# Re-phased software pipeline for the butterfly FFN chunks on TensorE, ScalarE and VectorE

A Trainium2 kernel in raw Bass, reviewed for correctness before it was run.

## The reference

~~~python
import numpy as np
import jax
import jax.numpy as jnp
def _softmax(x, axis=-1):
    return jax.nn.softmax(x, axis=axis)
def _gelu(x):
    return jax.nn.gelu(x, approximate=True)
def _silu(x):
    return jax.nn.silu(x)
def _sigmoid(x):
    return jax.nn.sigmoid(x)
def _layernorm(x, axis=-1, eps=1e-05):
    m = jnp.mean(x, axis=axis, keepdims=True)
    v = jnp.var(x, axis=axis, keepdims=True)
    return (x - m) / jnp.sqrt(v + eps)
def _scatter_add(tgt, idx, src, axis=0):
    return tgt.at[idx].add(src)
def _segment_sum(src, seg, n):
    return jax.ops.segment_sum(src, seg, n)
kernel_name = 'mk_seq_postln_d1_jaxref_r8_0b10b1'
def setup_inputs(seed: int=0):
    np.random.seed(seed)
    _w = jnp.asarray
    def _L0_attn_setup():
        import jax, jax.numpy as jnp
        import numpy as np
        DIM = 128
        HEADS = 16
        DIM_HEAD = 64
        key = jax.random.key(seed)
        ks = jax.random.split(key, 6)
        inner = HEADS * DIM_HEAD
        s = lambda fan_in: 1.0 / np.sqrt(fan_in)
        return {'x': jax.random.normal(ks[0], (4, 512, DIM), dtype=jnp.float32), 'W_qkv': jax.random.normal(ks[1], (DIM, inner * 3), dtype=jnp.float32) * s(DIM), 'W_f': jax.random.normal(ks[2], (DIM_HEAD, DIM_HEAD), dtype=jnp.float32) * s(DIM_HEAD), 'b_f': jax.random.normal(ks[3], (DIM_HEAD,), dtype=jnp.float32) * 0.01, 'W_out': jax.random.normal(ks[4], (inner, DIM), dtype=jnp.float32) * s(inner), 'b_out': jax.random.normal(ks[5], (DIM,), dtype=jnp.float32) * 0.01}
    _L0_attn_in = _L0_attn_setup()
    def _L0_ffn_setup():
        import jax, jax.numpy as jnp
        import numpy as np
        D_MODEL = 128
        EXPANSION = 4
        D_HIDDEN = D_MODEL * EXPANSION
        NUM_STAGES = int(np.log2(D_HIDDEN))
        def butterfly(y, weights, dim):
            lead = y.shape[:-1]
            for stage in range(weights.shape[0]):
                s = 2 ** stage
                nb = dim // (2 * s)
                yr = y.reshape(*lead, nb, 2, s)
                a = yr[..., 0, :]
                b = yr[..., 1, :]
                w = weights[stage].reshape(nb, s, 2, 2)
                na = w[..., 0, 0] * a + w[..., 0, 1] * b
                nb2 = w[..., 1, 0] * a + w[..., 1, 1] * b
                y = jnp.stack([na, nb2], axis=-2).reshape(*lead, dim)
            return y
        key = jax.random.key(seed)
        ks = jax.random.split(key, 6)
        B, S = (4, 256)
        x = jax.random.normal(ks[0], (B, S, D_MODEL), jnp.float32)
        W_exp = jax.random.normal(ks[1], (D_MODEL, D_HIDDEN), jnp.float32) * 0.02
        b_exp = jnp.zeros((D_HIDDEN,), jnp.float32)
        up_weights = jax.random.normal(ks[2], (NUM_STAGES, D_HIDDEN // 2, 2, 2), jnp.float32) * 0.02
        up_bias = jnp.zeros((D_HIDDEN,), jnp.float32)
        down_weights = jax.random.normal(ks[3], (NUM_STAGES, D_HIDDEN // 2, 2, 2), jnp.float32) * 0.02
        W_con = jax.random.normal(ks[4], (D_HIDDEN, D_MODEL), jnp.float32) * 0.02
        b_con = jnp.zeros((D_MODEL,), jnp.float32)
        down_bias = jnp.zeros((D_MODEL,), jnp.float32)
        return dict(x=x, W_exp=W_exp, b_exp=b_exp, up_weights=up_weights, up_bias=up_bias, down_weights=down_weights, W_con=W_con, b_con=b_con, down_bias=down_bias)
    _L0_ffn_in = _L0_ffn_setup()
    _d = {'L0_attn_x': _L0_attn_in['x'], 'L0_attn_W_qkv': _L0_attn_in['W_qkv'], 'L0_attn_W_f': _L0_attn_in['W_f'], 'L0_attn_b_f': _L0_attn_in['b_f'], 'L0_attn_W_out': _L0_attn_in['W_out'], 'L0_attn_b_out': _L0_attn_in['b_out'], 'L0_ffn_W_exp': _L0_ffn_in['W_exp'], 'L0_ffn_b_exp': _L0_ffn_in['b_exp'], 'L0_ffn_up_weights': _L0_ffn_in['up_weights'], 'L0_ffn_up_bias': _L0_ffn_in['up_bias'], 'L0_ffn_down_weights': _L0_ffn_in['down_weights'], 'L0_ffn_W_con': _L0_ffn_in['W_con'], 'L0_ffn_b_con': _L0_ffn_in['b_con'], 'L0_ffn_down_bias': _L0_ffn_in['down_bias']}
    _x0 = _d['L0_attn_x']
    _d['L0_attn_x'] = jax.random.normal(jax.random.fold_in(jax.random.key(seed), 1), (4, 1024, 128), dtype=_x0.dtype)
    del _x0
    return _d
def reference(L0_attn_x, L0_attn_W_qkv, L0_attn_W_f, L0_attn_b_f, L0_attn_W_out, L0_attn_b_out, L0_ffn_W_exp, L0_ffn_b_exp, L0_ffn_up_weights, L0_ffn_up_bias, L0_ffn_down_weights, L0_ffn_W_con, L0_ffn_b_con, L0_ffn_down_bias):
    def _L0_attn_ref(x, W_qkv, W_f, b_f, W_out, b_out):
        import jax, jax.numpy as jnp
        import numpy as np
        DIM = 128
        HEADS = 16
        DIM_HEAD = 64
        B, N, C = x.shape
        H, D = (HEADS, DIM_HEAD)
        qkv = x @ W_qkv
        q, k, v = jnp.split(qkv, 3, axis=-1)
        reshape = lambda t: t.reshape(B, N, H, D).transpose(0, 2, 1, 3)
        q, k, v = (reshape(q), reshape(k), reshape(v))
        fmap = lambda t: jax.nn.relu(t @ W_f + b_f)
        q = fmap(q)
        k = fmap(k)
        kv = jnp.einsum('bhnd,bhne->bhde', k, v)
        out = jnp.einsum('bhnd,bhde->bhne', q, kv)
        k_sum = k.sum(axis=2)
        normalizer = jnp.einsum('bhnd,bhd->bhn', q, k_sum)
        out = out / (normalizer[..., None] + 1e-06)
        out = out.transpose(0, 2, 1, 3).reshape(B, N, H * D)
        return out @ W_out + b_out
    def _L0_ffn_ref(x, W_exp, b_exp, up_weights, up_bias, down_weights, W_con, b_con, down_bias):
        import jax, jax.numpy as jnp
        import numpy as np
        D_MODEL = 128
        EXPANSION = 4
        D_HIDDEN = D_MODEL * EXPANSION
        NUM_STAGES = int(np.log2(D_HIDDEN))
        def butterfly(y, weights, dim):
            lead = y.shape[:-1]
            for stage in range(weights.shape[0]):
                s = 2 ** stage
                nb = dim // (2 * s)
                yr = y.reshape(*lead, nb, 2, s)
                a = yr[..., 0, :]
                b = yr[..., 1, :]
                w = weights[stage].reshape(nb, s, 2, 2)
                na = w[..., 0, 0] * a + w[..., 0, 1] * b
                nb2 = w[..., 1, 0] * a + w[..., 1, 1] * b
                y = jnp.stack([na, nb2], axis=-2).reshape(*lead, dim)
            return y
        h = jnp.einsum('bsd,dh->bsh', x, W_exp) + b_exp
        h = butterfly(h, up_weights, D_HIDDEN)
        h = jax.nn.gelu(h + up_bias, approximate=False)
        h = butterfly(h, down_weights, D_HIDDEN)
        y = jnp.einsum('bsh,hd->bsd', h, W_con) + b_con
        return y + down_bias
    x = L0_attn_x
    x = _layernorm(x + _L0_attn_ref(x, L0_attn_W_qkv, L0_attn_W_f, L0_attn_b_f, L0_attn_W_out, L0_attn_b_out), axis=-1)
    x = _layernorm(x + _L0_ffn_ref(x, L0_ffn_W_exp, L0_ffn_b_exp, L0_ffn_up_weights, L0_ffn_up_bias, L0_ffn_down_weights, L0_ffn_W_con, L0_ffn_b_con, L0_ffn_down_bias), axis=-1)
    return x
_drawn_inputs = setup_inputs
def setup_inputs(seed=0):
    import zlib
    import numpy as np
    out = dict(_drawn_inputs(seed))
    spreads = {'L0_ffn_b_exp': (0.0, 0.1),
     'L0_ffn_up_bias': (0.0, 0.1),
     'L0_ffn_b_con': (0.0, 0.1),
     'L0_ffn_down_bias': (0.0, 0.1)}
    factors = {'L0_attn_b_f': 8.0, 'L0_attn_b_out': 4.83}
    for name, (base, spread) in spreads.items():
        noise = np.random.default_rng([zlib.crc32(name.encode()), seed]).standard_normal(out[name].shape)
        drawn = base * np.exp(spread * noise) if base else spread * noise
        out[name] = jnp.asarray(drawn.astype(out[name].dtype))
    for name, factor in factors.items():
        out[name] = (out[name] * factor).astype(out[name].dtype)
    return out
~~~

## The kernel before

This version passed the check below.

Parts that the change does not touch are left out, as marked.

~~~python
import concourse.bass as bass
from concourse import mybir
from contextlib import ExitStack
def postln_linear_attention_butterfly_ffn_kernel(
    nc: bass.Bass,
    x: bass.AP,
    W_qkv: bass.AP,
    W_f: bass.AP,
    b_f: bass.AP,
    W_out: bass.AP,
    b_out: bass.AP,
    W_exp: bass.AP,
    b_exp: bass.AP,
    up_weights: bass.AP,
    up_bias: bass.AP,
    down_weights: bass.AP,
    W_con: bass.AP,
    b_con: bass.AP,
    down_bias: bass.AP,
    out: bass.AP,
):
    fp32 = mybir.dt.float32
    fp32r = mybir.dt.float32r
    ALU = mybir.AluOpType
    ACT = mybir.ActivationFunctionType
    BATCH, N, C = x.shape
    D = W_f.shape[0]
    HD = W_out.shape[0]
    HID = W_exp.shape[1]
    STAGES = up_weights.shape[0]
    PAIRS = HD // 128
    TILES = N // 128
    CH = 512
    CHUNKS = N // CH
    STEPS = CHUNKS * PAIRS
    QUADS = CH // 128
    HT = HID // 128
    ALLCH = BATCH * CHUNKS
    SUMS = TILES - 1
    NORM_EPS = 1e-6
    LN_EPS = 1e-5
# ... lines 42 to 44 left out
    with ctx:
        def sb(name, shape, dt=fp32):
            return ctx.enter_context(nc.sbuf_tensor(name, shape, dt))
        def pb(name, shape):
            return ctx.enter_context(nc.psum_tensor(name, shape, fp32))
        def sem(name):
            return ctx.enter_context(nc.semaphore(name))
# ... lines 52 to 120 left out
        COEF = 4 * (HID // 2)
        COEFS = 2
# ... lines 123 to 208 left out
        s_wdl = sem("wdn_lo")
        s_fxh = sem("ffn_x_hi")
        s_fxl = sem("ffn_x_lo")
        s_h = sem("hidden_projected")
        s_g = sem("hidden_gelu")
# ... lines 214 to 226 left out
        LO_DVE = sum(lo_on_dve(a) for a in range(STEPS))
        LO_POOL = STEPS - LO_DVE
        def wait_qn_lo(eng, b, a):
            if lo_on_dve(a):
                eng.wait_ge(s_qnld, b * LO_DVE + sum(lo_on_dve(i) for i in range(a + 1)))
            else:
                eng.wait_ge(s_qnlp, b * LO_POOL + sum(not lo_on_dve(i) for i in range(a + 1)))
        SLOTS = TILES + 3
        block = ctx.enter_context(nc.Block())
        @block.sync
        def _(sp):
# ... lines 238 to 251 left out
            def load_coef(n):
                if n >= COEFS:
                    m = n - COEFS
                    if m < STAGES:
                        sp.wait_ge(s_up, 3 * (m + 1))
                        sp.wait_ge(s_ub, 3 * (m + 1))
                    else:
                        sp.wait_ge(s_dn, 3 * (m - STAGES + 1))
                w, stage = (up_weights, n) if n < STAGES else (down_weights, 2 * STAGES - 1 - n)
                row = w[stage, :, :, :].rearrange("(o k) i j -> o (k i j)", o=1)
                sp.dma_start(coef[:, n % COEFS, :], row.to_broadcast([128, COEF])).then_inc(s_coef[n % COEFS], 16)
# ... lines 263 to 278 left out
            sp.dma_start(x_res[:, :, :], xs_view[BATCH - 1, :, :, :]).then_inc(s_xres, 16)
            for c in range(ALLCH):
                sp.wait_ge(s_yo, c + 1)
                sp.dma_start(out_view[c, :, :, :], y_out[:, c % 2, :, :]).then_inc(s_out[c % 2], 16)
            for r in range(2):
                sp.wait_ge(s_out[r], 16 * (ALLCH // 2))
        @block.gpsimd
        def _(pool):
# ... lines 287 to 332 left out
            def k_sum(b, s):
# ... lines 334 to 336 left out
                if s == 1:
                    if not isinstance(b, int):
                        pool.wait_ge(s_kcol, b)
                    g.tensor_tensor(k_total[:, :], k[:, 0, :], k[:, 1, :], ALU.add).then_inc(s_ks, 1)
                else:
                    pool.wait_ge(s_ks, b * SUMS + s - 1)
                    g.tensor_tensor(k_total[:, :], k_total[:, :], k[:, s % 2, :], ALU.add).then_inc(s_ks, 1)
# ... lines 344 to 373 left out
            with pool.Fori(0, BATCH - 1) as b:
                slots(b, True)
            slots(BATCH - 1, False)
            def hidden_lo(c, r):
# ... lines 378 to 383 left out
            hidden_lo(0, 0)
            with pool.Fori(0, ALLCH // 2 - 1) as i:
                for r in range(2):
                    hidden_lo(2 * i + r + 1, 1 - r)
                    rstd_out(2 * i + r, r)
            hidden_lo(ALLCH - 1, 1)
            rstd_out(ALLCH - 2, 0)
            rstd_out(ALLCH - 1, 1)
        @block.tensor
        def _(pe):
            t = nc.tensor
            def product(dst, pairs, start, stop):
                for n, (lhsT, rhs) in enumerate(pairs):
                    last = t.matmul(dst, lhsT, rhs, start=start and n == 0, stop=stop and n == len(pairs) - 1)
                return last
            def split(dst, lhs, rhs, start=True, stop=True):
                (lh, ll), (rh, rl) = lhs, rhs
                return product(dst, [(lh, rh), (lh, rl), (ll, rh)], start, stop)
            banks = [pz[:, 0:CH], pz[:, CH:], pa[:, 0:CH], pa[:, CH:], pq[:, 0:CH], pq[:, CH:]]
            ORDER = [2, 3, 0, 1, 4, 5]
# ... lines 404 to 411 left out
            for n, (grp, dst) in enumerate([(2, pc[:, :]), (3, pd[:, :]), (0, pz[:, 0:CH]), (1, pz[:, CH:])]):
                if n % 2 == 0:
                    pe.wait_ge(s_wTa, n // 2 + 1)
                else:
                    pe.wait_ge(s_wTd, n // 2 + 1)
                for i in range(4):
                    col = (grp * 4 + i) * 128
                    last = t.matmul(dst[:, i * 128:(i + 1) * 128], wT[:, col:col + 128], wf_diag[:, :],
                                    start=True, stop=True)
                last.then_inc(s_fold, 1)
            def transpose_x(n):
# ... lines 423 to 434 left out
            for n, dst in enumerate([pq[:, 0:CH], pq[:, CH:], pc[:, :], pd[:, :]]):
                for i in range(2):
                    pair = 2 * n + i
                    col = 2 * HD + pair * 128
                    last = t.matmul(dst[:, i * 256:(i + 1) * 256], wT[:, col:col + 128],
                                    wout_diag[:, pair, :, :].rearrange("p h c -> p (h c)"), start=True, stop=True)
                last.then_inc(s_fold, 1)
            def project_k(b, s, half):
                if s == 0:
                    pe.wait_ge(s_xTh, b + 1)
                    pe.wait_ge(s_xTl, b + 1)
                else:
                    pe.wait_ge(s_kb, b * 2 * TILES + 2 * (s - 1) + half + 1)
                tok = slice(s * 128, (s + 1) * 128)
# ... lines 449 to 467 left out
            def ksum(b):
                pe.wait_ge(s_ks, SUMS * (b + 1))
                for p in range(PAIRS):
                    last = t.matmul(pc[:, p:p + 1], k_total[:, p * 128:(p + 1) * 128], ones[:, :],
                                    start=True, stop=True)
                last.then_inc(s_kcol, 1)
            def head_maps(b):
                pe.wait_ge(s_kx, b + 1)
                pe.wait_ge(s_q, STEPS * (b + 1))
                for p in range(PAIRS):
                    for h in range(2):
                        last = t.matmul(pq[h * D:(h + 1) * D, p * 128:(p + 1) * 128],
                                        kx[:, (2 * p + h) * D:(2 * p + h + 1) * D], vo[:, 2 * p + h, :],
                                        start=True, stop=True)
                last.then_inc(s_m, 1)
            def norms(b):
# ... lines 484 to 492 left out
            def spread(b, a):
                c, p = a // PAIRS, a % PAIRS
                if a < 2:
                    pe.wait_ge(s_rp, b + 1)
                    pe.wait_ge(s_ml, b + 1)
                else:
                    pe.wait_ge(s_qn, b * STEPS + a - 1)
                j, n = 2 * c + p // 4, p % 4
                sel = select[:, j, 2 * n:2 * n + 2, :].rearrange("p h m -> p (h m)")
                t.matmul(pq[:, (a % 2) * CH:(a % 2 + 1) * CH], sel, recip_parts[:, :],
                         start=True, stop=True).then_inc(s_rb, 1)
            def add_attn(b, a):
                c, p = a // PAIRS, a % PAIRS
# ... lines 506 to 543 left out
            for s in range(TILES + 2):
                if 2 <= s:
                    add_kx(0, s - 2)
                if s < TILES:
                    project_k(0, s, 0)
                    project_k(0, s, 1)
            pe.wait_ge(s_voa, 2)
            pe.wait_ge(s_vod, 2)
            pe.wait_ge(s_kb, 2 * TILES)
            for i in range(STEPS):
                project_q(0, i)
            pe.wait_ge(s_wffn, 48)
            for i in range(HT):
                last = t.transpose(pd[:, i * 128:(i + 1) * 128], wcon_raw[:, i, :], ident[:, :])
            last.then_inc(s_wct, 1)
            pe.wait_ge(s_wcc, 1)
            with t.Fori(0, BATCH - 1) as b:
                pe.wait_ge(s_kx, b + 1)
                transpose_x(b + 1)
                ksum(b)
                head_maps(b)
                norms(b)
                slots(b, True)
                pe.wait_ge(s_kb, (b + 2) * 2 * TILES)
                pe.wait_ge(s_qn, (b + 1) * STEPS)
                for i in range(STEPS):
                    project_q(b + 1, i)
                    if i == 0:
                        transpose_x1(CHUNKS * b)
                    if i == 4:
                        pe.wait_ge(s_x1c, CHUNKS * b + 1)
                        transpose_attn(CHUNKS * b + 1)
                    if i == 14:
                        transpose_x1(CHUNKS * b + 1)
                pe.wait_ge(s_x1c, CHUNKS * b + 2)
            last_b = BATCH - 1
            ksum(last_b)
            head_maps(last_b)
            norms(last_b)
            slots(last_b, False)
            transpose_x1(CHUNKS * last_b)
            pe.wait_ge(s_x1c, CHUNKS * last_b + 1)
            transpose_attn(CHUNKS * last_b + 1)
            pe.wait_ge(s_ub, 3 * STAGES)
            for i in range(HT):
                last = t.matmul(pz[:, i:i + 1], y_bias[:, i * 128:(i + 1) * 128], ones[0:1, :],
                                start=True, stop=True)
            last.then_inc(s_bT, 1)
            pe.wait_ge(s_dn, 3 * STAGES)
            for i in range(HT):
                last = t.transpose(pz[:, CH + i * 128:CH + (i + 1) * 128], y_dn[:, i * 128:(i + 1) * 128], ident[:, :])
            last.then_inc(s_wdt, 1)
            transpose_x1(CHUNKS * last_b + 1)
            pe.wait_ge(s_bc, 2)
            pe.wait_ge(s_wdl, 1)
            pe.wait_ge(s_wuh, 1)
            pe.wait_ge(s_wul, 1)
            def up(c, r, first=False):
                pe.wait_ge(s_fxh, c + 1)
                pe.wait_ge(s_fxl, c + 1)
                for i in range(HT):
                    if not first:
                        pe.wait_ge(s_g, HT * (c - 1) + i + 1)
                    cols = slice(i * 128, (i + 1) * 128)
                    tok = slice(r * CH, (r + 1) * CH)
                    split(ring[i], (wup_h[:, cols], wup_l[:, cols]), (xT_h[:, tok], xT_l[:, tok])).then_inc(s_h, 1)
            def down(c, r, first=False):
                if not first:
                    pe.wait_ge(s_y, c - 1)
                for i in range(HT):
                    if i % 2 == 0:
                        pe.wait_ge(s_gl, 2 * c + i // 2 + 1)
                    last = split(pa[:, r * CH:(r + 1) * CH], (wdn_h[:, i, :], wdn_l[:, i, :]),
                                 (hid_h[r][:, i, :], hid_l[r][:, i, :]), i == 0, i == HT - 1)
                last.then_inc(s_dp, 1)
            def transpose_y(c, r, first=False):
                pe.wait_ge(s_y, c + 1)
                if not first:
                    pe.wait_ge(s_yo, c - 1)
                for i in range(QUADS):
                    last = t.transpose([pc, pd][r][:, i * 128:(i + 1) * 128], yT[r][:, i * 128:(i + 1) * 128],
                                       ident[:, :])
                last.then_inc(s_yt, 1)
            up(0, 0, first=True)
            pe.wait_ge(s_x1c, ALLCH)
            up(1, 1)
            down(0, 0, first=True)
            up(2, 0)
            transpose_y(0, 0, first=True)
            down(1, 1, first=True)
            with t.Fori(1, ALLCH // 2 - 1) as i:
                for r in range(2):
                    up(2 * i + r + 1, 1 - r)
                    transpose_y(2 * i + r - 1, 1 - r)
                    down(2 * i + r, r)
            up(ALLCH - 1, 1)
            transpose_y(ALLCH - 3, 1)
            down(ALLCH - 2, 0)
            transpose_y(ALLCH - 2, 0)
            down(ALLCH - 1, 1)
            transpose_y(ALLCH - 1, 1)
        @block.scalar
        def _(act):
            a_ = nc.scalar
            act.wait_ge(s_wfz, 1)
            for h in range(2):
                act.dma_start(wf_diag[h * D:(h + 1) * D, h * D:(h + 1) * D], W_f).then_inc(s_wf, 16)
                act.dma_start(bf_col[h * D:(h + 1) * D, :], b_f.rearrange("(p o) -> p o", o=1)).then_inc(s_bias, 16)
            act.dma_start(bf_row[:, :], b_f.rearrange("(o n) -> o n", o=1).to_broadcast([128, D])).then_inc(s_bias, 16)
            act.dma_start(bout_col[:, :], b_out.rearrange("(p o) -> p o", o=1)).then_inc(s_bias, 16)
            act.dma_start(bcon_col[:, :], b_con.rearrange("(p o) -> p o", o=1)).then_inc(s_bias, 16)
            act.dma_start(bdn_raw[:, :], down_bias.rearrange("(p o) -> p o", o=1)).then_inc(s_bias, 16)
            for i in range(HT):
                act.dma_start(bup_raw[:, i:i + 1],
                              up_bias[i * 128:(i + 1) * 128].rearrange("(p o) -> p o", o=1)).then_inc(s_bias, 16)
            def hi(dst, src, done):
                a_.activation(dst, src, ACT.Copy).then_inc(done, 1)
            for n, grp in [(0, 2), (2, 0), (4, 4)]:
                act.wait_ge(s_wT, n + 1)
                bank = [pz[:, 0:CH], None, pa[:, 0:CH], None, pq[:, 0:CH]][n]
                a_.activation(wT[:, grp * CH:(grp + 1) * CH], bank, ACT.Copy).then_inc(s_wTa, 1)
            act.wait_ge(s_fold, 1)
            hi(wk_h[:, 0:CH], pc[:, :], s_wh)
            act.wait_ge(s_fold, 2)
            hi(wk_h[:, CH:], pd[:, :], s_wh)
            def x_hi(b):
                act.wait_ge(s_xTp, 2 * (b + 1))
                hi(xT_h[:, :], pa[:, :], s_xTh)
                hi(x_h[:, :, :], xs[:, :, :], s_xh)
            x_hi(0)
            act.wait_ge(s_fold, 4)
            wq_flat = wq_h[:, :, :].rearrange("p a m -> p (a m)")
            for half in range(2):
                hi(wq_flat[:, half * CH:(half + 1) * CH], pz[:, half * CH:(half + 1) * CH], s_wh)
            vo_flat = vo[:, :, :].rearrange("p a m -> p (a m)")
            for n, bank in [(0, pq[:, 0:CH]), (2, pc[:, :])]:
                act.wait_ge(s_fold, 5 + n)
                a_.activation(vo_flat[:, n * CH:(n + 1) * CH], bank, ACT.Copy).then_inc(s_voa, 1)
            act.wait_ge(s_const, 11)
            hi(select[:, :, :, :].rearrange("p a h m -> p (a h m)"),
               select_raw.rearrange("p a h m -> p (a h m)"), s_sel)
            act.wait_ge(s_bias, 16 * (6 + HT))
            def k_relu(b, s):
                act.wait_ge(s_kb, b * 2 * TILES + 2 * s + 2)
                kt = k[:, s % 2, :]
                if s >= 2:
                    act.wait_ge(s_kxt, b * TILES + s - 1)
                a_.activation(k_h[:, s % 2, :], kt, ACT.Relu).then_inc(s_kh, 1)
                act.wait_ge(s_kh, b * TILES + s + 1)
                a_.activation(kt, kt, ACT.Relu).then_inc(s_k, 1)
            def kx_copy(b):
                act.wait_ge(s_kxt, TILES * (b + 1))
                a_.activation(kx[:, :], pa[:, :], ACT.Copy).then_inc(s_kx, 1)
            def q_relu(b, i):
                p, c = i // CHUNKS, i % CHUNKS
                act.wait_ge(s_qp, b * STEPS + i + 1)
                a_.activation(q[:, p, c * CH:(c + 1) * CH], ring[i % 4], ACT.Relu,
                              bias=bf_col[:, :]).then_inc(s_q, 1)
            def qn_hi(b, a):
                act.wait_ge(s_qn, b * STEPS + a + 1)
                if a >= 4:
                    act.wait_ge(s_at, b * STEPS + a - 3)
                hi(qn_h[:, a % 4, :], qn[:, a % 2, :], s_qnh)
            def attn_copy(c):
                act.wait_ge(s_at, PAIRS * (c + 1))
                a_.activation(attnT[:, :], pc[:, :], ACT.Identity, bias=bout_col[:, :]).then_inc(s_atc, 1)
            def x1T_copy(c):
                act.wait_ge(s_x1t, c + 1)
                act.wait_ge(s_up, 3 * STAGES)
                act.wait_ge(s_ub, 3 * STAGES)
                act.wait_ge(s_dn, 3 * STAGES)
                a_.activation(x1T[:, c * CH:(c + 1) * CH] if isinstance(c, int) else x1T[:, bass.ds(c * CH, CH)],
                              pd[:, :], ACT.Copy).then_inc(s_x1c, 1)
            def slots(b, more):
                for s in range(SLOTS):
                    if 2 <= s < TILES + 2:
                        qn_hi(b, 2 * (s - 2))
                    if s == 7:
                        attn_copy(CHUNKS * b)
                    if more and s < TILES:
                        k_relu(b + 1, s)
                    if 2 <= s < TILES + 2:
                        qn_hi(b, 2 * (s - 2) + 1)
                    if s == 1:
                        act.wait_ge(s_r, b + 1)
                        hi(recip_h[:, :], recip[:, :], s_rh)
            for s in range(TILES):
                k_relu(0, s)
            kx_copy(0)
            act.wait_ge(s_fold, 8)
            for i in range(STEPS):
                q_relu(0, i)
            act.wait_ge(s_wct, 1)
            a_.activation(y_dn[:, :], pd[:, :], ACT.Copy).then_inc(s_wcc, 1)
            with a_.Fori(0, BATCH - 1) as b:
                x_hi(b + 1)
                act.wait_ge(s_m, b + 1)
                hi(m_h[:, :, :].rearrange("p a c -> p (a c)"), pq[:, :], s_mh)
                slots(b, True)
                attn_copy(CHUNKS * b + 1)
                kx_copy(b + 1)
                for i in range(STEPS):
                    q_relu(b + 1, i)
                    if i == 4:
                        x1T_copy(CHUNKS * b)
                x1T_copy(CHUNKS * b + 1)
            last_b = BATCH - 1
            act.wait_ge(s_m, last_b + 1)
            hi(m_h[:, :, :].rearrange("p a c -> p (a c)"), pq[:, :], s_mh)
            slots(last_b, False)
            act.wait_ge(s_up, 3 * STAGES)
            hi(wup_h[:, :], y_up[:, :], s_wuh)
            x1T_copy(CHUNKS * last_b)
            attn_copy(CHUNKS * last_b + 1)
            def ffn_x_hi(c, r, first=False):
                if not first:
                    act.wait_ge(s_h, HT * (c - 1))
                hi(xT_h[:, r * CH:(r + 1) * CH],
                   x1T[:, c * CH:(c + 1) * CH] if isinstance(c, int) else x1T[:, bass.ds(c * CH, CH)], s_fxh)
            ffn_x_hi(0, 0, first=True)
            ffn_x_hi(1, 1, first=True)
            act.wait_ge(s_wdt, 1)
            hi(wdn_h[:, :, :].rearrange("p a c -> p (a c)"), pz[:, CH:], s_wdh)
            x1T_copy(CHUNKS * last_b + 1)
            act.wait_ge(s_bc, 2)
            def gelu(c, r, first=False):
                for i in range(HT):
                    act.wait_ge(s_h, HT * c + i + 1)
                    if i == 0 and not first:
                        act.wait_ge(s_gl, 2 * (c - 1))
                    a_.activation(hid[:, r, i, :], ring[i], ACT.Gelu, bias=bup_col[:, i:i + 1]).then_inc(s_g, 1)
                    if i % 2:
                        act.wait_ge(s_g, HT * c + i + 1)
                        if i == 1 and not first:
                            act.wait_ge(s_dp, c - 1)
                        hi(hid_h[r][:, i - 1:i + 1, :], hid[:, r, i - 1:i + 1, :], s_gh)
            gelu(0, 0, first=True)
            gelu(1, 1, first=True)
            ffn_x_hi(2, 0)
            ffn_x_hi(3, 1)
            with a_.Fori(1, ALLCH // 2 - 1) as i:
                for r in range(2):
                    gelu(2 * i + r, r)
                    ffn_x_hi(2 * i + r + 2, r)
            for r in range(2):
                gelu(ALLCH - 2 + r, r)
        @block.vector
        def _(dve):
            v = nc.vector
            def lo(dst, src, high, done):
                v.tensor_tensor(dst, src, high.bitcast(fp32), ALU.subtract).then_inc(done, 1)
            v.memset(wout_diag, 0.0).then_inc(s_zero, 1)
            for n, grp in [(1, 3), (3, 1), (5, 5)]:
                dve.wait_ge(s_wT, n + 1)
                bank = {1: pz[:, CH:], 3: pa[:, CH:], 5: pq[:, CH:]}[n]
                v.tensor_copy(wT[:, grp * CH:(grp + 1) * CH], bank).then_inc(s_wTd, 1)
            dve.wait_ge(s_wh, 1)
            lo(wk_l[:, 0:CH], pc[:, :], wk_h[:, 0:CH], s_wl)
            dve.wait_ge(s_wh, 2)
            lo(wk_l[:, CH:], pd[:, :], wk_h[:, CH:], s_wl)
            def x_lo(b):
                dve.wait_ge(s_xTh, b + 1)
                lo(xT_l[:, :], pa[:, :], xT_h[:, :], s_xTl)
                dve.wait_ge(s_xh, b + 1)
                lo(x_l[:, :, :], xs[:, :, :], x_h[:, :, :], s_xl)
            x_lo(0)
            wq_lf = wq_l[:, :, :].rearrange("p a m -> p (a m)")
            wq_hf = wq_h[:, :, :].rearrange("p a m -> p (a m)")
            for half in range(2):
                cols = slice(half * CH, (half + 1) * CH)
                dve.wait_ge(s_wh, 3 + half)
                lo(wq_lf[:, cols], pz[:, cols], wq_hf[:, cols], s_wl)
            vo_flat = vo[:, :, :].rearrange("p a m -> p (a m)")
            for n, bank in [(1, pq[:, CH:]), (3, pd[:, :])]:
                dve.wait_ge(s_fold, 5 + n)
                v.tensor_copy(vo_flat[:, n * CH:(n + 1) * CH], bank).then_inc(s_vod, 1)
            dve.wait_ge(s_bias, 16 * (6 + HT))
            dve.wait_ge(s_sel, 1)
            def k_bias(b, s):
                for half in range(2):
                    dve.wait_ge(s_kp, b * 2 * TILES + 2 * s + half + 1)
                    if half == 0 and s >= 2:
                        dve.wait_ge(s_ks, b * SUMS + max(1, s - 2))
                    if half == 0 and s < 2 and not isinstance(b, int):
                        dve.wait_ge(s_ks, b * SUMS)
                    cols = slice(half * CH, (half + 1) * CH)
                    v.tensor_tensor(k[:, s % 2, cols].rearrange("p (h d) -> p h d", d=D),
                                    pz[:, cols].rearrange("p (h d) -> p h d", d=D),
                                    bf_row[:, :].rearrange("p (o d) -> p o d", o=1).to_broadcast([128, CH // D, D]),
                                    ALU.add).then_inc(s_kb, 1)
            def k_lo(b, s):
                dve.wait_ge(s_k, b * TILES + s + 1)
                lo(k_l[:, s % 2, :], k[:, s % 2, :], k_h[:, s % 2, :], s_kl)
            def normalise_q(b, a):
                c, p = a // PAIRS, a % PAIRS
                dve.wait_ge(s_rb, b * STEPS + a + 1)
                if a >= 2:
                    wait_qn_lo(dve, b, a - 2)
                v.tensor_tensor(qn[:, a % 2, :], q[:, p, c * CH:(c + 1) * CH], pq[:, (a % 2) * CH:(a % 2 + 1) * CH],
                                ALU.mult).then_inc(s_qn, 1)
            def qn_lo(b, a):
                if not lo_on_dve(a):
                    return
                dve.wait_ge(s_qnh, b * STEPS + a + 1)
                lo(qn_l[:, a % 4, :], qn[:, a % 2, :], qn_h[:, a % 4, :], s_qnld)
            def layer_norm_1(c, token):
                dve.wait_ge(s_att, c + 1)
                dve.wait_ge(s_xres, 16 * token[0] + 16)
                v.tensor_tensor(x1_pre[:, :, :], pd[:, :].rearrange("p (t c) -> p t c", t=QUADS),
                                x_res[:, token[1]:token[1] + QUADS, :], ALU.add).then_inc(s_x1p, 1)
                dve.wait_ge(s_x1p, c + 1)
                for i in range(QUADS):
                    v.bn_stats(stats[:, i, :], x1_pre[:, i, :]).then_inc(s_st, 1)
                dve.wait_ge(s_st, QUADS * (c + 1))
                v.memset(scratch[:, :], 0.0)
                for i in range(QUADS):
                    v.bn_aggr(mean_var[:, i, :], stats[:, i, :]).then_inc(s_mv, 1)
            def layer_norm_1_end(c):
                dve.wait_ge(s_rs, c + 1)
                for i in range(QUADS):
                    ins = v.tensor_scalar(x1[:, i, :], x1_pre[:, i, :], mean_var[:, i, 0:1], rstd[:, i:i + 1],
                                          ALU.subtract, ALU.mult)
                ins.then_inc(s_x1, 1)
            def row_stage(y, part, n, st, done, base, transposed):
                s = 1 << st
                w = coef[0:part, n % COEFS, :].rearrange("p (k s i j) -> p k i s j", s=s, i=2, j=2)
                yv = y.rearrange("p (k i s) -> p k i s", i=2, s=s)
                dve.wait_ge(s_coef[n % COEFS], 16 * (n // COEFS + 1))
                if base:
                    dve.wait_ge(done, base)
                for j in range(2):
                    src = yv[:, :, j:j + 1, :].to_broadcast([part, HID // (2 * s), 2, s])
                    dst = dve_term[j][0:part, :].rearrange("p (k i s) -> p k i s", i=2, s=s)
                    wj = w[:, :, j, :, :].rearrange("p k s i -> p k i s") if transposed else w[:, :, :, :, j]
                    v.tensor_tensor(dst, wj, src, ALU.mult).then_inc(done, 1)
                dve.wait_ge(done, base + 2)
# ... lines 880 to 882 left out
            def down_stage(m):
                row_stage(y_dn[:, :], 128, STAGES + m, STAGES - 1 - m, s_dn, 3 * m, True)
            def head(b):
                dve.wait_ge(s_kcol, b + 1)
# ... lines 887 to 892 left out
                dve.wait_ge(s_np, b + 1)
                v.tensor_scalar(norm[:, :], pd[:, :], NORM_EPS, None, ALU.add).then_inc(s_ne, 1)
                dve.wait_ge(s_ne, b + 1)
                v.reciprocal(recip[:, :], norm[:, :]).then_inc(s_r, 1)
            def recip_split(b):
                dve.wait_ge(s_rh, b + 1)
                dve.wait_ge(s_r, b + 1)
                v.scalar_tensor_tensor(recip_parts[:, :], recip_h[:, :].bitcast(fp32), part_b[:, :], recip[:, :],
                                       ALU.mult, ALU.add).then_inc(s_rp, 1)
            def slots(b, more):
                for s in range(SLOTS):
                    if more and s < TILES:
                        k_bias(b + 1, s)
                    if s == 1:
                        recip_split(b)
                    if 2 <= s < TILES + 2:
                        normalise_q(b, 2 * (s - 2))
                    if more and 1 <= s <= TILES:
                        k_lo(b + 1, s - 1)
                    if 2 <= s < TILES + 2:
                        normalise_q(b, 2 * (s - 2) + 1)
                    if 2 <= s < TILES + 2:
                        qn_lo(b, 2 * (s - 2) + 1)
                    if s == 9:
                        layer_norm_1(CHUNKS * b, (b, 0))
                layer_norm_1_end(CHUNKS * b)
            dve.wait_ge(s_wffn, 48)
            for st in range(3):
                bias_stage(st)
            for s in range(TILES + 1):
                if s < TILES:
                    k_bias(0, s)
                if s:
                    k_lo(0, s - 1)
            for st in range(3, STAGES):
                bias_stage(st)
            dve.wait_ge(s_wcc, 1)
            dve.wait_ge(s_const, 11 + 32)
            dve.wait_ge(s_ub, 3 * STAGES)
            for m in range(STAGES):
                down_stage(m)
            with v.Fori(0, BATCH - 1) as b:
                x_lo(b + 1)
                head(b)
                slots(b, True)
                layer_norm_1(CHUNKS * b + 1, (b, QUADS))
                layer_norm_1_end(CHUNKS * b + 1)
            last_b = BATCH - 1
            head(last_b)
            slots(last_b, False)
            dve.wait_ge(s_wuh, 1)
            lo(wup_l[:, :], y_up[:, :], wup_h[:, :], s_wul)
            dve.wait_ge(s_bT, 1)
            v.tensor_tensor(bup_col[:, :], bup_raw[:, :], pz[:, 0:HT], ALU.add).then_inc(s_bc, 1)
            v.tensor_tensor(bdn_col[:, :], bcon_col[:, :], bdn_raw[:, :], ALU.add).then_inc(s_bc, 1)
            layer_norm_1(CHUNKS * last_b + 1, (last_b, QUADS))
            layer_norm_1_end(CHUNKS * last_b + 1)
            def tokens(c):
                return x1T[:, c * CH:(c + 1) * CH] if isinstance(c, int) else x1T[:, bass.ds(c * CH, CH)]
            def ffn_x_lo(c, r):
                dve.wait_ge(s_fxh, c + 1)
                lo(xT_l[:, r * CH:(r + 1) * CH], tokens(c), xT_h[:, r * CH:(r + 1) * CH], s_fxl)
            ffn_x_lo(0, 0)
            ffn_x_lo(1, 1)
            dve.wait_ge(s_wdh, 1)
            lo(wdn_l[:, :, :].rearrange("p a c -> p (a c)"), pz[:, CH:],
               wdn_h[:, :, :].rearrange("p a c -> p (a c)"), s_wdl)
            dve.wait_ge(s_bc, 2)
            def residual(c, r):
                dve.wait_ge(s_dp, c + 1)
                v.scalar_tensor_tensor(yT[r], pa[:, r * CH:(r + 1) * CH], bdn_col[:, :], tokens(c),
                                       ALU.add, ALU.add).then_inc(s_y, 1)
            def layer_norm_2(c, r):
                bank = [pc, pd][r]
                dve.wait_ge(s_yt, c + 1)
                for i in range(QUADS):
                    v.bn_stats(stats2[:, r, i, :], bank[:, i * 128:(i + 1) * 128]).then_inc(s_st2, 1)
                dve.wait_ge(s_st2, QUADS * (c + 1))
                v.memset(scratch[:, :], 0.0)
                for i in range(QUADS):
                    v.bn_aggr(mean_var2[:, r, i, :], stats2[:, r, i, :]).then_inc(s_mv2, 1)
            def layer_norm_2_end(c, r, stored):
                bank = [pc, pd][r]
                dve.wait_ge(s_rs2, c + 1)
                if stored is not None:
                    dve.wait_ge(s_out[r], 16 * stored)
                for i in range(QUADS):
                    ins = v.tensor_scalar(y_out[:, r, i, :], bank[:, i * 128:(i + 1) * 128],
                                          mean_var2[:, r, i, 0:1], rstd2[:, r, i:i + 1], ALU.subtract, ALU.mult)
                ins.then_inc(s_yo, 1)
            residual(0, 0)
            ffn_x_lo(2, 0)
            layer_norm_2(0, 0)
            residual(1, 1)
            ffn_x_lo(3, 1)
            layer_norm_2_end(0, 0, None)
            layer_norm_2(1, 1)
            with v.Fori(1, ALLCH // 2 - 1) as i:
                for r in range(2):
                    residual(2 * i + r, r)
                    ffn_x_lo(2 * i + r + 2, r)
                    if r == 0:
                        layer_norm_2_end(2 * i - 1, 1, i - 1)
                    else:
                        layer_norm_2_end(2 * i, 0, i)
                    layer_norm_2(2 * i + r, r)
            c = ALLCH - 2
            residual(c, 0)
            layer_norm_2_end(c - 1, 1, c // 2 - 1)
            layer_norm_2(c, 0)
            layer_norm_2_end(c, 0, c // 2)
            residual(c + 1, 1)
            layer_norm_2(c + 1, 1)
            layer_norm_2_end(c + 1, 1, c // 2)
_INS = ['L0_attn_x', 'L0_attn_W_qkv', 'L0_attn_W_f', 'L0_attn_b_f', 'L0_attn_W_out', 'L0_attn_b_out',
        'L0_ffn_W_exp', 'L0_ffn_b_exp', 'L0_ffn_up_weights', 'L0_ffn_up_bias', 'L0_ffn_down_weights',
        'L0_ffn_W_con', 'L0_ffn_b_con', 'L0_ffn_down_bias']
def kernel(**inputs):
    import numpy as _np
    import concourse.bacc as _bacc
    from concourse import mybir as _mybir
    from concourse.bass_utils import run_bass_kernel_spmd as _run
    nc = _bacc.Bacc("TRN2", target_bir_lowering=False, num_devices=1)
    arrays, args = {}, []
    for name in _INS:
        a = _np.ascontiguousarray(inputs[name])
        arrays[f"in_{name}_dram"] = a
        args.append(nc.dram_tensor(f"in_{name}_dram", a.shape, _mybir.dt.from_np(a.dtype), kind="ExternalInput").ap())
    shape = inputs['L0_attn_x'].shape
    args.append(nc.dram_tensor("out_0_dram", shape, _mybir.dt.from_np(_np.dtype('float32')), kind="ExternalOutput").ap())
    postln_linear_attention_butterfly_ffn_kernel(nc, *args)
    r = _run(nc, [arrays], core_ids=[0])
    return r.results[0]["out_0_dram"]
~~~

## The change

The FFN phase walks eight 512-token chunks through up-projection, GELU, down-projection, residual, transpose and layer norm, with double-buffered halves chosen by chunk parity. The change shifts the rolled loops by one chunk. Chunks 0 to 2 become the prologue, the `Fori` bodies handle chunks `2 * i + 1 + n`, and only chunk 7 remains for the tail. On ScalarE `ffn_x_hi(2, 0)` moves ahead of the next GELU and the loop body now has `ffn_x_hi` before `gelu`, and on VectorE each `ffn_x_lo` sits at the head of a chunk's step, so that all three engines share one loop shape with a short epilogue.

~~~diff
--- before.py
+++ after.py
@@ -630,16 +630,17 @@
             down(0, 0, first=True)
             up(2, 0)
             transpose_y(0, 0, first=True)
             down(1, 1, first=True)
+            up(3, 1)
+            transpose_y(1, 1, first=True)
+            down(2, 0)
             with t.Fori(1, ALLCH // 2 - 1) as i:
-                for r in range(2):
-                    up(2 * i + r + 1, 1 - r)
-                    transpose_y(2 * i + r - 1, 1 - r)
-                    down(2 * i + r, r)
-            up(ALLCH - 1, 1)
-            transpose_y(ALLCH - 3, 1)
-            down(ALLCH - 2, 0)
+                for n in range(2):
+                    c, r = 2 * i + 1 + n, 1 - n
+                    up(c + 1, 1 - r)
+                    transpose_y(c - 1, 1 - r)
+                    down(c, r)
             transpose_y(ALLCH - 2, 0)
             down(ALLCH - 1, 1)
             transpose_y(ALLCH - 1, 1)
         @block.scalar
@@ -777,17 +778,18 @@
                         if i == 1 and not first:
                             act.wait_ge(s_dp, c - 1)
                         hi(hid_h[r][:, i - 1:i + 1, :], hid[:, r, i - 1:i + 1, :], s_gh)
             gelu(0, 0, first=True)
+            ffn_x_hi(2, 0)
             gelu(1, 1, first=True)
-            ffn_x_hi(2, 0)
             ffn_x_hi(3, 1)
+            gelu(2, 0)
             with a_.Fori(1, ALLCH // 2 - 1) as i:
-                for r in range(2):
-                    gelu(2 * i + r, r)
-                    ffn_x_hi(2 * i + r + 2, r)
-            for r in range(2):
-                gelu(ALLCH - 2 + r, r)
+                for n in range(2):
+                    c, r = 2 * i + 1 + n, 1 - n
+                    ffn_x_hi(c + 1, 1 - r)
+                    gelu(c, r)
+            gelu(ALLCH - 1, 1)
         @block.vector
         def _(dve):
             v = nc.vector
             def lo(dst, src, high, done):
@@ -983,28 +985,25 @@
             residual(0, 0)
             ffn_x_lo(2, 0)
             layer_norm_2(0, 0)
             residual(1, 1)
-            ffn_x_lo(3, 1)
             layer_norm_2_end(0, 0, None)
             layer_norm_2(1, 1)
+            ffn_x_lo(3, 1)
+            residual(2, 0)
+            layer_norm_2_end(1, 1, None)
+            layer_norm_2(2, 0)
             with v.Fori(1, ALLCH // 2 - 1) as i:
-                for r in range(2):
-                    residual(2 * i + r, r)
-                    ffn_x_lo(2 * i + r + 2, r)
-                    if r == 0:
-                        layer_norm_2_end(2 * i - 1, 1, i - 1)
-                    else:
-                        layer_norm_2_end(2 * i, 0, i)
-                    layer_norm_2(2 * i + r, r)
-            c = ALLCH - 2
-            residual(c, 0)
-            layer_norm_2_end(c - 1, 1, c // 2 - 1)
-            layer_norm_2(c, 0)
-            layer_norm_2_end(c, 0, c // 2)
-            residual(c + 1, 1)
-            layer_norm_2(c + 1, 1)
-            layer_norm_2_end(c + 1, 1, c // 2)
+                for n in range(2):
+                    c, r = 2 * i + 1 + n, 1 - n
+                    ffn_x_lo(c + 1, 1 - r)
+                    residual(c, r)
+                    layer_norm_2_end(c - 1, 1 - r, i)
+                    layer_norm_2(c, r)
+            residual(ALLCH - 1, 1)
+            layer_norm_2_end(ALLCH - 2, 0, ALLCH // 2 - 1)
+            layer_norm_2(ALLCH - 1, 1)
+            layer_norm_2_end(ALLCH - 1, 1, ALLCH // 2 - 1)
 _INS = ['L0_attn_x', 'L0_attn_W_qkv', 'L0_attn_W_f', 'L0_attn_b_f', 'L0_attn_W_out', 'L0_attn_b_out',
         'L0_ffn_W_exp', 'L0_ffn_b_exp', 'L0_ffn_up_weights', 'L0_ffn_up_bias', 'L0_ffn_down_weights',
         'L0_ffn_W_con', 'L0_ffn_b_con', 'L0_ffn_down_bias']
 def kernel(**inputs):
~~~

## The check

The check is the build for the chip, then a run in the instruction-level simulator with its race detector on. The run must end, and the outputs must be finite and agree with the reference within bounds. The ways it can end:

A. it passes
B. a data race: two accesses to the same memory (SBUF, PSUM or DRAM) that nothing orders, a PSUM bank conflict among them
C. a semaphore race: a wait that different increments can meet, or an increment or clear that is not ordered with a wait and can change what the wait sees
D. deadlock or hang: instructions wait on each other for ever, whether the build finds the cycle, the simulator stops, or the run times out
E. NaN or inf turns up in an output or on the way
F. wrong values: finite, but they differ from the reference by more than the check allows
G. a read of memory that was never written or still holds another tile's data, or an access out of bounds
H. the build refuses the kernel: no space, an operand or instruction that the hardware rules do not allow, or a check of the builder such as low-precision accumulation
I. the chip stops the program with an error

## The review, before the run

With BATCH=4, N=1024 and CH=512, `ALLCH` is 8 and `HT` is 4. `Fori(1, ALLCH // 2 - 1)` runs i = 1 and 2.

**Unrolled engine orders (highest risk)**
- PE: up0, up1, down0, up2, ty0, down1, up3, ty1, down2, up4, ty2, down3, and so on to ty7. This matches the old PE order exactly.
- ACT: gelu0, fxh2, gelu1, fxh3, gelu2, fxh4, gelu3, and so on to gelu7.
- DVE: res0, fxl2, ln0, res1, lne0, ln1, fxl3, res2, lne1, ln2, fxl4, res3, and so on.

The old DVE order was res1, fxl3, lne0, ln1. There, `ffn_x_lo(c + 2)` ran before `layer_norm_2(c)`. The new order puts it after.

**The cross-engine wait**
- PE reaches `up(3, 1)` after `down(1, 1)`. It begins with `pe.wait_ge(s_fxl, c + 1)`, so it needs `s_fxl >= 4`.
- In the code shown, `s_fxl` rises by one per `ffn_x_lo`. Chunks 0, 1 and 2 give 3, and the fourth increment is `ffn_x_lo(3, 1)`.
- DVE issues `ffn_x_lo(3, 1)` only after `layer_norm_2(1, 1)`, which opens with `dve.wait_ge(s_yt, c + 1)`, so it needs `s_yt >= 2`.
- `s_yt` rises once per `transpose_y`. `transpose_y(0, 0)` gives 1, and the second comes from `transpose_y(1, 1, first=True)`.
- PE issues that transpose after `up(3, 1)`.

So PE holds `up(3, 1)` for `s_fxl` = 4 while DVE holds `layer_norm_2(1, 1)` for `s_yt` = 2. Each engine's stream is in order, so neither can step past its wait.

Everything before this point completes:
- fxl2 follows res0, which needs only down0.
- up2 gets fxh2, fxl2 and gelu1.
- ty0 and ln0 run, then down1 and res1.
- Pool supplies hl1 and rstd 0, so lne0 finishes.

The others then stall behind the pair. ACT reaches `gelu(3, 1)` and waits for `s_h >= 13` with 12 available. Pool waits for chunk 1's statistics. SP waits for `s_yo >= 2`.

The loop body has the same cycle. `ffn_x_lo(c + 1, 1 - r)` follows `layer_norm_2(c - 1)`, but PE does `up(c + 1, 1 - r)` before `transpose_y(c - 1, 1 - r)`. Fixing only the prologue would not help.

**Other places, checked and safe**
- `ffn_x_hi(2, 0)` now precedes `gelu(1, 1)`. It waits for `s_h >= 4`, so up0 has read `xT_h[:, 0:CH]`. up0 had itself waited for `s_fxl >= 1`, so DVE's read is finished too.
- Chunk 2 of `x1T` is visible to it. PE passed `s_x1c >= 7` before up0, and `s_h` carries that to ACT. Chunk 7 is read only after gelu1, which is behind `pe.wait_ge(s_x1c, ALLCH)`.
- GELU buffers: `s_gl >= 2 * (c - 1)` and `s_dp >= c - 1` still protect `hid` and `hid_h`. Parity `r = 1 - n` matches `c % 2`.
- The PSUM `pa` halves are guarded by `s_y >= c - 1`, and pc/pd by `s_yo >= c - 1`. `first=True` on chunk 1's transpose only drops a wait for zero.
- `yT[r]` reuse: PE issues ty(c-2) before down(c), and residual(c) waits on `s_dp`.
- `y_out` reuse needs `c // 2` earlier stores on that side. The loop's `i` gives 1, 1, 2, 2 for chunks 2 to 5, and the tail gives 3 and 3.
- Each chunk 0 to 7 appears exactly once per stage, so total counts match. Shapes, dtypes and arithmetic are unchanged.

The least trustworthy place is `ffn_x_lo(3, 1)` after `layer_norm_2(1, 1)` on VectorE, together with its copy in the loop. The totals agree; only the order is impossible.

Chances: A 2%, B 1%, C 1%, D 94%, E 0.5%, F 0.5%, G 0.5%, H 0.5%, I 0%.

Forecast: D.

## The result

The version deadlocked.

~~~text
DeadlockException: Deadlock detected!
simulate(): machine quiescent with 19 timeline(s) still parked — deadlock:
  core 0 I-127: parked on SemWait { wait: SyncWait { sync_type: semaphore, id: 189, ant_name: Some("y_normalised"), wait_mode: sem_ge_imm, wait_value: Some(2), wait_reg: None }, receive_overhead_ns: 0 }
  core 0 I-1743: parked on SemWait { wait: SyncWait { sync_type: semaphore, id: 177, ant_name: Some("ffn_x_lo"), wait_mode: sem_ge_imm, wait_value: Some(4), wait_reg: None }, receive_overhead_ns: 12 }
  core 0 I-2464: parked on SemWait { wait: SyncWait { sync_type: semaphore, id: 178, ant_name: Some("hidden_projected"), wait_mode: sem_ge_reg, wait_value: None, wait_reg: Some("Activation_tmp_2460") }, receive_overhead_ns: 4 }
  core 0 I-3181: parked on SemWait { wait: SyncWait { sync_type: semaphore, id: 184, ant_name: Some("y_transposed"), wait_mode: sem_ge_imm, wait_value: Some(2), wait_reg: None }, receive_overhead_ns: 7 }
  core 0 I-3182: parked on DeviceAcquire { device: Engine { engine: DVE, component: WAIT_STAGE }, role: OTHER, parts: DeviceParts { mask: 65535, mode: 0 } }
  core 0 I-3183: parked on DeviceAcquire { device: Engine { engine: DVE, component: WAIT_STAGE }, role: OTHER, parts: DeviceParts { mask: 65535, mode: 0 } }
  core 0 I-3184: parked on DeviceAcquire { device: Engine { engine: DVE, component: WAIT_STAGE }, role: OTHER, parts: DeviceParts { mask: 65535, mode: 0 } }
  core 0 I-3186: parked on DeviceAcquire { device: Engine { engine: DVE, component: WAIT_STAGE }, role: OTHER, parts: DeviceParts { mask: 65535, mode: 0 } }
  core 0 I-3187: parked on DeviceAcquire { device: Engine { engine: DVE, component: WAIT_STAGE }, role: OTHER, parts: DeviceParts { mask: 65535, mode: 0 } }
  core 0 I-3188: parked on DeviceAcquire { device: Engine { engine: DVE, component: WAIT_STAGE }, role: OTHER, parts: DeviceParts { mask: 65535, mode: 0 } }
  core 0 I-3189: parked on DeviceAcquire { device: Engine { engine: DVE, component: WAIT_STAGE }, role: OTHER, parts: DeviceParts { mask: 65535, mode: 0 } }
  core 0 I-3190: parked on DeviceAcquire { device: Engine { engine: DVE, component: WAIT_STAGE }, role: OTHER, parts: DeviceParts { mask: 65535, mode: 0 } }
  core 0 I-3197: parked on DeviceAcquire { device: Engine { engine: DVE, component: ISSUE_QUEUE }, role: OTHER, parts: DeviceParts { mask: 65535, mode: 0 } }
  core 0 I-605: parked on SemWait { wait: SyncWait { sync_type: semaphore, id: 186, ant_name: Some("mean_var2_done"), wait_mode: sem_ge_reg, wait_value: None, wait_re
~~~

## The repair

A later version passed the same check. Against the failing version:

~~~diff
--- before.py
+++ after.py
@@ -977,34 +977,31 @@
                 bank = [pc, pd][r]
                 dve.wait_ge(s_rs2, c + 1)
                 if stored is not None:
                     dve.wait_ge(s_out[r], 16 * stored)
                 for i in range(QUADS):
                     ins = v.tensor_scalar(y_out[:, r, i, :], bank[:, i * 128:(i + 1) * 128],
                                           mean_var2[:, r, i, 0:1], rstd2[:, r, i:i + 1], ALU.subtract, ALU.mult)
                 ins.then_inc(s_yo, 1)
             residual(0, 0)
-            ffn_x_lo(2, 0)
-            layer_norm_2(0, 0)
-            residual(1, 1)
-            layer_norm_2_end(0, 0, None)
-            layer_norm_2(1, 1)
-            ffn_x_lo(3, 1)
-            residual(2, 0)
-            layer_norm_2_end(1, 1, None)
-            layer_norm_2(2, 0)
+            for c, r in [(1, 1), (2, 0)]:
+                ffn_x_lo(c + 1, 1 - r)
+                layer_norm_2(c - 1, 1 - r)
+                residual(c, r)
+                layer_norm_2_end(c - 1, 1 - r, None)
             with v.Fori(1, ALLCH // 2 - 1) as i:
                 for n in range(2):
                     c, r = 2 * i + 1 + n, 1 - n
                     ffn_x_lo(c + 1, 1 - r)
+                    layer_norm_2(c - 1, 1 - r)
                     residual(c, r)
                     layer_norm_2_end(c - 1, 1 - r, i)
-                    layer_norm_2(c, r)
+            layer_norm_2(ALLCH - 2, 0)
             residual(ALLCH - 1, 1)
             layer_norm_2_end(ALLCH - 2, 0, ALLCH // 2 - 1)
             layer_norm_2(ALLCH - 1, 1)
             layer_norm_2_end(ALLCH - 1, 1, ALLCH // 2 - 1)
 _INS = ['L0_attn_x', 'L0_attn_W_qkv', 'L0_attn_W_f', 'L0_attn_b_f', 'L0_attn_W_out', 'L0_attn_b_out',
         'L0_ffn_W_exp', 'L0_ffn_b_exp', 'L0_ffn_up_weights', 'L0_ffn_up_bias', 'L0_ffn_down_weights',
         'L0_ffn_W_con', 'L0_ffn_b_con', 'L0_ffn_down_bias']
 def kernel(**inputs):
     import numpy as _np
~~~

## Which parts matter

Each of these was run through the same check:

- only the part of the repair at lines 986 to 994 (from `ffn_x_lo(2, 0)`) of the failing version: deadlocked, as before
- only the part of the repair at lines 999 to 1001 (from `residual(c, r)`) of the failing version: deadlocked, as before

## Why

**The fault.** VectorE issues `ffn_x_lo(3, 1)` too late, after `layer_norm_2(1, 1)`. TensorE must run `up(3, 1)` before it makes the transposes that this layer norm needs.

TensorE, in code order:
- The prologue runs `down(1, 1, first=True)`, `up(3, 1)`, `transpose_y(1, 1, first=True)`.
- `up(3, 1)` contains `pe.wait_ge(s_fxl, c + 1)`, so it waits for 4.
- Chunks 0, 1 and 2 have supplied 3 increments. The fourth is `ffn_x_lo(3, 1)`.

VectorE, in code order:
- It runs `residual(1, 1)`, `layer_norm_2_end(0, 0, None)`, `layer_norm_2(1, 1)`, `ffn_x_lo(3, 1)`.
- `layer_norm_2(1, 1)` opens with `dve.wait_ge(s_yt, c + 1)`, so it waits for 2.
- `transpose_y(0, 0)` gave 1. The second increment belongs to `transpose_y(1, 1, first=True)`, which stands behind `up(3, 1)`.

TensorE therefore waits for an increment that stands behind VectorE's wait, and VectorE waits for one that stands behind TensorE's wait. Both streams run in order.

The message shows this pair: `ffn_x_lo` with `wait_value: Some(4)` and `y_transposed` with `wait_value: Some(2)`. Both are immediate waits, as the unrolled prologue with literal chunk numbers would give.

The other entries follow from the pair:
- `y_normalised` at 2 fits SP's second store, `sp.wait_ge(s_yo, c + 1)` with c = 1.
- `hidden_projected` against a register fits ScalarE inside its `Fori`. By count, `ffn_x_hi(4, 0)` needs 12, and three `up` calls give 12. `gelu(3, 1)` then needs 13.
- `mean_var2_done` fits an engine waiting for chunk 1's statistics.
- The `WAIT_STAGE` and `ISSUE_QUEUE` entries name the VectorE engine and fit instructions queued behind its wait.

The version before the change ran `residual(1, 1)`, `ffn_x_lo(3, 1)`, `layer_norm_2_end(0, 0, None)`, `layer_norm_2(1, 1)`. The low half for chunk c + 2 was ready before the wait on chunk c's transposes.

**The repair.** Unrolled, it makes one kind of change on VectorE. Each `ffn_x_lo(c + 1)` now stands before `layer_norm_2(c - 1)`, for c = 2 to 6. Everything else keeps its relative order: `residual(c)` and then `layer_norm_2_end(c - 1)` follow as before.

The new order matches TensorE's `up(c + 1)`, `transpose_y(c - 1)`, `down(c)`: `up` needs `ffn_x_lo`, `transpose_y` feeds `layer_norm_2` and `down` feeds `residual`. That removes the cycle and hides nothing from the check.

- The prologue part, from line 986, swaps chunk 3's low half with chunk 1's layer norm. It also drops `layer_norm_2(2, 0)`.
- The loop part, from line 999, moves the layer norm to the middle of the trip and takes over chunk 2. The added `layer_norm_2(ALLCH - 2, 0)` replaces the layer norm that the last trip used to end with.

Folding the prologue into `for c, r in [(1, 1), (2, 0)]` is only a way of writing it. The TensorE and ScalarE changes did not need undoing.

**The part runs.** Each part alone deadlocked, so both are needed together.
- The loop part alone leaves the prologue cycle in place.
- The prologue part alone never issues `layer_norm_2` for chunk 2 before `layer_norm_2_end(2, 0, i)`. By the code, that call waits on `s_rs2` for 3, and the statistics never come.

The run of the prologue part therefore does not test the failing version's loop order by itself. Reading the code, that order would also cycle: a prologue `layer_norm_2(2, 0)` needs `transpose_y(2, 0)`, which stands behind `up(4, 0)`. That needs `ffn_x_lo(4, 0)`, the first statement of the loop. This is not run.

**Not settled.** The waits reached in the two part runs are not printed. The tool's list is cut off. The declarations that tie `y_transposed`, `y_normalised` and `mean_var2_done` to their variables are left out, so those links rest on names and values.

## On a chip

Yes. The waits are ordinary semaphore waits that can never be met, so the kernel would hang and the execute would end in the runtime's timeout; this rests on the code and on the Trainium skill's page "Debugging Trainium Hangs", which lists unsatisfiable semaphore waits among the causes of hangs. It was not run on a chip.

## The review in hindsight

The review was right in both cause and letter. The deciding step was to write out the new unrolled order per engine and set it against the old one. It saw that "`ffn_x_lo(c + 2)` ran before `layer_norm_2(c)`" in the old order and after it in the new one. It then put numbers on both waits, `s_fxl` at 4 and `s_yt` at 2, which are the values in the message. The SP wait for 2 also matches, and the stalls forecast for ScalarE and Pool fit the register waits in the list.

"Fixing only the prologue would not help" agrees with the part run. By the code, though, that run stops on a different cause: the prologue part also drops `layer_norm_2(2, 0)`, so it does not prove the loop's cycle. The review's argument for the loop, from the two code orders, stands on its own but was not run.

## What to carry to other kernels

When a software pipeline is re-phased across several in-order engines, write out each engine's unrolled sequence before and after, and look for any producer that has moved behind a wait. For each such move, check whether the awaited increment stands behind a wait for that same producer on the other engine. Equal totals of increments and waits prove nothing about order: here every chunk appeared once per stage and the kernel still stopped. Where a repair moves a step from the prologue into the loop, the two edits must go in together: here the prologue edit alone drops chunk 2's layer norm, and by the code the loop edit alone would list it twice.
